# A change to a kernel

A Trainium2 kernel in raw Bass. Each change is traced through the code before it is run; then its result is given, and at the end why.

## The inputs

From the reference program:

~~~python
kernel_name = 'mk_seq_postln_d1_jaxref_r4_2d740a'
_drawn_inputs = setup_inputs
def setup_inputs(seed: int=0):
    np.random.seed(seed)
    _w = jnp.asarray
    def _L0_attn_setup():
        import jax, jax.numpy as jnp
        import numpy as np
        B, T, C = (2, 512, 512)
        NH, NKV, HD = (16, 8, 64)
        SOFTCAP = 50.0
        ROPE_BASE = 10000.0
        def _rotate_half(x):
            x1, x2 = (x[..., :x.shape[-1] // 2], x[..., x.shape[-1] // 2:])
            return jnp.concatenate((-x2, x1), axis=-1)
        def _rope_cos_sin(t, head_dim, dtype):
            inv_freq = 1.0 / ROPE_BASE ** (jnp.arange(0, head_dim, 2, dtype=jnp.int32).astype(jnp.float32) / head_dim)
            pos = jnp.arange(t, dtype=jnp.float32)
            freqs = pos[:, None] * inv_freq[None, :]
            emb = jnp.concatenate((freqs, freqs), axis=-1)
            return (jnp.cos(emb).astype(dtype)[None, None], jnp.sin(emb).astype(dtype)[None, None])
        key = jax.random.key(seed)
        ks = jax.random.split(key, 5)
        s = 0.02
        return {'X': jax.random.normal(ks[0], (B, T, C), dtype=jnp.float32), 'Wq': jax.random.normal(ks[1], (C, NH * HD), dtype=jnp.float32) * s, 'Wk': jax.random.normal(ks[2], (C, NKV * HD), dtype=jnp.float32) * s, 'Wv': jax.random.normal(ks[3], (C, NKV * HD), dtype=jnp.float32) * s, 'Wo': jax.random.normal(ks[4], (NH * HD, C), dtype=jnp.float32) * s}
    _L0_attn_in = _L0_attn_setup()
    def _L0_ffn_setup():
        import jax, jax.numpy as jnp
        import numpy as np
        EPS = 1e-07
        def per_token_quant_int8(x, eps=EPS):
            absmax = jnp.max(jnp.abs(x), axis=-1, keepdims=True)
            scale = jnp.maximum(absmax, eps) / 127.0
            q = jnp.clip(jnp.round(x / scale), -128, 127).astype(jnp.int8)
            return (q, scale)
        key = jax.random.key(seed)
        k1, k2, k3, k4 = jax.random.split(key, 4)
        B, S, IN, OUT = (4, 1024, 512, 512)
        x = jax.random.normal(k1, (B, S, IN), dtype=jnp.float32)
        weight = jax.random.randint(k2, (OUT, IN), -127, 128, dtype=jnp.int32).astype(jnp.int8)
        w_scale = jax.random.uniform(k3, (OUT, 1), dtype=jnp.float32) * 0.01 + 0.0001
        bias = jax.random.normal(k4, (OUT,), dtype=jnp.float32)
        return {'x': x, 'weight': weight, 'w_scale': w_scale, 'bias': bias}
    _L0_ffn_in = _L0_ffn_setup()
    _d = {'L0_attn_X': _L0_attn_in['X'], 'L0_attn_Wq': _L0_attn_in['Wq'], 'L0_attn_Wk': _L0_attn_in['Wk'], 'L0_attn_Wv': _L0_attn_in['Wv'], 'L0_attn_Wo': _L0_attn_in['Wo'], 'L0_ffn_weight': _L0_ffn_in['weight'], 'L0_ffn_w_scale': _L0_ffn_in['w_scale'], 'L0_ffn_bias': _L0_ffn_in['bias']}
    _x0 = _d['L0_attn_X']
    _d['L0_attn_X'] = jax.random.normal(jax.random.fold_in(jax.random.key(seed), 1), (4, 1024, 512), dtype=_x0.dtype)
    del _x0
    return _d
def setup_inputs(seed=0):
    import zlib
    import numpy as np
    out = dict(_drawn_inputs(seed))
    spreads = {}
    factors = {'L0_attn_Wq': 8.0, 'L0_attn_Wk': 8.0}
    for name, (base, spread) in spreads.items():
        noise = np.random.default_rng([zlib.crc32(name.encode()), seed]).standard_normal(out[name].shape)
        drawn = base * np.exp(spread * noise) if base else spread * noise
        out[name] = jnp.asarray(drawn.astype(out[name].dtype))
    for name, factor in factors.items():
        out[name] = (out[name] * factor).astype(out[name].dtype)
    return out
~~~

## The kernel

This version passes the check below. Parts that the changes do not touch are left out, as marked.

~~~python
from contextlib import ExitStack
import numpy as np
import concourse.bass as bass
from concourse import mybir
ALU = mybir.AluOpType
ACT = mybir.ActivationFunctionType
F32 = mybir.dt.float32
F32R = mybir.dt.float32r
BF16 = mybir.dt.bfloat16
F16 = mybir.dt.float16
I8 = mybir.dt.int8
I32 = mybir.dt.int32
AX_X = mybir.AxisListType.X
P = 128
NH, NKV, HD = 16, 8, 64
# ... lines 16 to 34 left out
):
    B, T, C = X.shape
    NT = T // P
    KC = C // P
    REP = NH // NKV
    KO = NH * HD // P
# ... lines 41 to 43 left out
    UB = 4
    U = UB * B
# ... lines 46 to 51 left out
    assert (T, C, REP, HD, KC, NT) == (1024, 512, 2, 64, 4, 8)
# ... lines 53 to 85 left out
    y_scratch = nc.dram_tensor("y_scratch", [G, VJ, KO, REP * GQ], F32, kind="Internal").ap()
    r_scratch = nc.dram_tensor("r_scratch", [2, G, KO * REP * GQ], F32, kind="Internal").ap()
# ... lines 88 to 90 left out
    with ExitStack() as ctx:
        place = {}
        def sb(name, shape, dt=F32):
            place[name] = (nc.sbuf_base + 31) // 32 * 32
            return ctx.enter_context(nc.sbuf_tensor(name, shape, dt))
        def over(name, base, shape, dt, skip=0):
            return nc.alloc_sbuf_tensor_at(name, shape, dt, offset=place[base] + skip)
        def sem(name):
            return ctx.enter_context(nc.semaphore(name))
        KB = 1024
        xT = sb("xT", [P, 2, KC, T], F32R)
        x_raw = over("x_raw", "xT", [P, KC, T], F32, skip=4 * KC * T)
        v = sb("v", [P, NT, VW], F32R)
        qk = sb("qk", [P, 2, 2, 4, T], F32R)
# ... lines 105 to 108 left out
        w_ring = sb("w_ring", [P, 4, 2, KC, P], F32R)
# ... lines 110 to 114 left out
        probs = sb("probs", [P, PRING, T])
        prob_lo = over("prob_lo", "probs", [P, PRING, T], F32R)
        w_v0 = over("w_v0", "probs", [P, 2, KC, C], F32R)
        raw_v = over("raw_v", "probs", [P, KC, C], F32, skip=8 * KB)
        prob_hi = sb("prob_hi", [P, HRING, T], F32R)
        z = over("z", "prob_hi", [P, 2, T], F32)[:, :, 0:C]
        q16 = over("q16", "prob_hi", [P, C], BF16, skip=4 * C)
        q16T = over("q16T", "prob_hi", [P, KC, P], BF16, skip=6 * C)
        f16 = over("f16", "prob_hi", [P, C], F16, skip=4 * (T + C))
        work = sb("work", [P, 2, 2, T])
        work_r = over("work_r", "work", [P, 2, 2, T], F32R)
        rows = over("rows", "work", [P, KO * P], F32R)
        last_tiles = over("last_tiles", "work", [P, 2, C], F32)
        y_raw = over("y_raw", "work", [P, YRING, KO, P], F32, skip=4 * KB)
        y_lo = over("y_lo", "work", [P, YRING, KO, P], F32R, skip=4 * KB)
        y_hi = [over("y_hi0", "probs", [P, KO, P], F32R, skip=12 * KB),
                over("y_hi1", "prob_hi", [P, KO, P], F32R, skip=8 * KB)]
        tables = over("tables", "work", [P, 2, NT, 4, HD // 2], F32)
        cosT = sb("cosT", [P, T])
        sinT = sb("sinT", [P, T])
        x_in = sb("x_in", [P, XRING, C])
        sums = over("sums", "x_in", [P, 2, 512], F32)
        table_rows = over("table_rows", "x_in", [P, 2, NT, HD // 2], F32)
        ffn_raw = over("ffn_raw", "x_in", [P, KC, C // 4], I32, skip=2 * KB)
        ffn_wT = sb("ffn_wT", [P, KC, C], BF16)
# ... lines 140 to 146 stand in the diff
        stats = sb("stats", [P, 2, 6])
        mv = sb("mv", [P, 2, 2])
        veps = sb("veps", [P, 2])
        rstd = sb("rstd", [P, 2])
        shift = sb("shift", [P, 2])
        minus_half = sb("minus_half", [P, 1])
        round_up = sb("round_up", [P, 1])
        round_down = sb("round_down", [P, 1])
        eps = sb("eps", [P, 1])
        amax = sb("amax", [P, 2])
        in_scale = sb("in_scale", [P, 4])
        inv_scale = sb("inv_scale", [P, 1])
        blocks = probs[:, :, :].rearrange("p a (h c) -> p (a h) c", h=2)
        FFN_BLOCK = (2, 4, 5)
        q_big = blocks[:, 3, :]
        ps = ctx.enter_context(nc.psum_tensor("ps", [P, 8, 512], F32))
        SPREAD_BANK, PV_BANK, PROJ_BANK = 2, 4, 6
        scores = ps[:, 0:4, :].rearrange("p (a h) c -> p a (h c)", a=2)
        q16_ps = ps[:, PV_BANK, 0:C // 2].bitcast(BF16)
        ffn_ps = ps[:, PV_BANK + 1, :]
        xT_loaded = [sem(f"xT_loaded{u}") for u in range(XU)]
        wv_raw_in = [sem(f"wv_raw_in{n}") for n in range(2)]
        wk_raw_in = sem("wk_raw_in")
        wq_raw_in = sem("wq_raw_in")
# ... lines 171 to 202 left out
        xT_hi = sem("xT_hi")
        xT_lo = sem("xT_lo")
        v_summed = sem("v_summed")
        v_hi_done = sem("v_hi_done")
        v_lo_done = sem("v_lo_done")
        projected = sem("projected")
        proj_read = sem("proj_read")
        rotated = sem("rotated")
        rope_hi = sem("rope_hi")
        rope_lo = sem("rope_lo")
        k_put = [[sem(f"k_put{n}{i}") for i in range(2)] for n in range(2)]
        q_put = [[[sem(f"q_put{n}{f}{i}") for i in range(2)] for f in range(2)] for n in range(2)]
        scored = sem("scored")
        capped = sem("capped")
        exped = sem("exped")
        masked = sem("masked")
        rounded = sem("rounded")
        low_done = sem("low_done")
        pv_done = sem("pv_done")
        sums_kept = sem("sums_kept")
        sums_put = [sem(f"sums_put{n}") for n in range(2)]
        div_loaded = [sem(f"div_loaded{c}") for c in range(G)]
        div_stored = [sem(f"div_stored{c}") for c in range(G)]
        inverse_done = sem("inverse_done")
# ... lines 227 to 232 stand in the diff
        rows_spread = sem("rows_spread")
        y_loaded = [sem(f"y_loaded{n}") for n in range(YRING)]
        y_scaled = sem("y_scaled")
        y_hi_done = sem("y_hi_done")
        y_lo_done = sem("y_lo_done")
        o_done = sem("o_done")
        x1_done = sem("x1_done")
        stat1 = sem("stat1")
        mv1 = sem("mv1")
        veps1 = sem("veps1")
        rstd1 = sem("rstd1")
        shift1 = sem("shift1")
        z_done = sem("z_done")
        amax_done = sem("amax_done")
        floor_done = sem("floor_done")
        inv_done = sem("inv_done")
        q_big_done = sem("q_big_done")
        q_done = sem("q_done")
        q_turned = sem("q_turned")
        qT_ready = sem("qT_ready")
        acc_done = sem("acc_done")
        scaled = sem("scaled")
        biased = sem("biased")
        x2_done = sem("x2_done")
# ... lines 257 to 263 left out
        def rows_upto(b, t):
            return b * NT + t + 1
# ... lines 266 to 289 left out
        def place_of(m, x):
            return (3 * m + x) % 2
        def wait_put(eng, m, x):
            for i in range(2):
                if x == 0:
                    eng.wait_ge(k_put[m % 2][i], k_puts_upto(m))
                else:
                    eng.wait_ge(q_put[m % 2][x - 1][i], q_puts_upto(m))
# ... lines 298 to 311 left out
        def rows_at(t):
            return 32 * (t % 2)
        def spread_bank(b, t):
            return PROJ_BANK if (b, t) == (B - 1, 0) else SPREAD_BANK
# ... lines 316 to 319 left out
        def chunk_at(b, u, s, steps):
            m = UB * b + u + 1
            if s in steps and m < U and not between(m, steps.index(s)):
# ... lines 323 to 348 left out
        def put(eng, m, x):
# ... lines 350 to 360 left out
            parts = work_r[:, place_of(m, x), :, :].bitcast(F32)
            for i in range(2):
# ... lines 363 to 367 left out
                else:
                    cols = slice((x - 1) * HT, x * HT)
                    for r in range(REP):
                        h = REP * i + r
# ... lines 372 to 377 left out
        def _(sp):
            def load_x_turned(b, u):
                sp.dma_start(x_raw[:, :, u * XW:(u + 1) * XW], x_cols[b, u]).then_inc(xT_loaded[u], 16)
            def load_x(b, t):
                if t >= XRING:
                    sp.wait_ge(x1_done, rows_upto(b, t - XRING))
                sp.dma_start(x_in[:, t % XRING, :], x_rows[b, t]).then_inc(x_loaded[t % XRING], 16)
            def load_y(b, t):
                if t >= YRING:
                    sp.wait_ge(o_done, rows_upto(b, t - YRING))
                for h in range(REP):
                    n0 = h * GQ + t % 2 * P
                    sp.dma_start(y_raw[h * HD:(h + 1) * HD, y_place(t), :, :], y_scratch[t // 2, 0:HD, :, n0:n0 + P]
                                 ).then_inc(y_loaded[t % YRING], 16)
            def load_div(b, c):
                n = groups_upto(b, NKV - 1, c)
                sp.wait_ge(sums_put[0], 16 * ((n + 1) // 2))
                sp.wait_ge(sums_put[1], 16 * (n // 2))
                sp.dma_start(div[:, c, :], y_scratch[c, ONE].rearrange("j n -> (j n)").rearrange("(p n) -> p n", p=P)
                             ).then_inc(div_loaded[c], 16)
            def store_inverse(b, c):
                sp.wait_ge(inverse_lo, divs_upto(b, c))
                for part in range(2):
                    sp.dma_start(r_scratch[part, c].rearrange("(p n) -> p n", p=P),
# ... lines 402 to 408 stand in the diff
                    sp.dma_start(rows[r0:r0 + REP, :].rearrange("h (k n) -> h k n", k=KO).bitcast(F32),
                                 r_scratch[part, t // 2].rearrange("(k h t n) -> t h k n", k=KO, h=REP, t=2)[t % 2]
                                 ).then_inc(rows_loaded[t % 2], 16)
            def ask_wk(m):
                if m >= 1:
                    sp.wait_ge(wk_hi_done, m)
                if m >= 2:
                    sp.wait_ge(wq_lo_done, m)
                sp.dma_start((raw_k1 if m else raw_k0)[:, :, :],
                             Wk.rearrange("(k p) n -> p k n", p=P)[:, :, m * P:(m + 1) * P]).then_inc(wk_raw_in, 16)
            def ask_wq(m):
                if m >= 1:
                    sp.wait_ge(wk_lo_done, m + 1)
                    sp.wait_ge(wq_hi_done, m)
                sp.dma_start((raw_q1 if m else raw_q0)[:, :, :],
                             Wq.rearrange("(k p) n -> p k n", p=P)[:, :, 2 * m * P:2 * (m + 1) * P]
                             ).then_inc(wq_raw_in, 16)
            def keep_wk(m):
                sp.wait_ge(wk_lo_done, m + 1)
                sp.dma_start(w_scratch[:, m * UW:m * UW + UW // 3],
                             w_ring[:, 0, :, :, :].rearrange("p w k n -> p (w k n)").bitcast(F32)).then_inc(wk_kept, 16)
            def keep_wq(m):
                sp.wait_ge(wq_lo_done, m + 1)
                sp.dma_start(w_scratch[:, m * UW + UW // 3:(m + 1) * UW],
                             w_ring[:, 1:3, :, :, :].rearrange("p x w k n -> p (x w k n)").bitcast(F32)
# ... lines 434 to 453 left out
                sp.dma_start(w_v[:, :, :, :].rearrange("p w k n -> p (w k n)")[:, cols].bitcast(F32),
                             wv_scratch[:, cols]).then_inc(wv_loaded, 16)
            def put_sums(b, j, c):
                n = groups_upto(b, j, c)
                slot = (n - 1) % 2
                sp.wait_ge(sums_kept, n)
                if b >= 1 and (j, c) == (0, 0):
                    for s in range(YRING):
                        sp.wait_ge(y_loaded[s], 2 * ring_upto(b - 1, NT - 1 - (NT - 1 - s) % YRING, YRING))
                    for d in div_loaded:
                        sp.wait_ge(d, 16 * b)
                sp.dma_start(y_scratch[c, :, j, :], sums[0:VJ, slot, :]).then_inc(sums_put[slot], 16)
            load_x_turned(0, 0)
            for n in range(2):
                ks = slice(n * KC // 2, (n + 1) * KC // 2)
                sp.dma_start(raw_v[:, ks, :], Wv.rearrange("(k p) n -> p k n", p=P)[:, ks, :]).then_inc(wv_raw_in[n], 16)
            load_x_turned(0, 1)
            ask_wk(0)
            for n, table in enumerate((rope_cos, rope_sin)):
                sp.dma_start(table_rows[:, n, :, :], table.rearrange("(t p) c -> p t c", p=P)).then_inc(tables_in, 16)
            load_x_turned(0, 2)
            load_x_turned(0, 3)
            ask_wq(0)
            sp.dma_start(wo_raw[:, :, :], Wo.rearrange("(k p) n -> p k n", p=P)).then_inc(wo_raw_in, 16)
# ... lines 478 to 484 stand in the diff
                         ).then_inc(wv_stored, 16)
            ask_wk(1)
            keep_wk(0)
            keep_wq(0)
            put(sp, 0, 0)
            put(sp, 0, 1)
            ask_wq(1)
            put(sp, 0, 2)
            keep_wk(1)
            sp.wait_ge(wo_hi_done, 4)
            sp.dma_start(wo_scratch[:, 0:KO * C], wo[:, 0, :, :].rearrange("p k n -> p (k n)").bitcast(F32)
                         ).then_inc(wo_stored, 16)
            sp.wait_ge(wo_lo_done, 4)
            sp.dma_start(wo_scratch[:, KO * C:2 * KO * C], wo[:, 1, :, :].rearrange("p k n -> p (k n)").bitcast(F32)
                         ).then_inc(wo_stored, 16)
            for b in range(B):
                last = min(UB * b + UB, U - 1)
                for u in range(UB):
                    m = UB * b + u + 1
                    for s in range(2 * NS):
                        g = u * 2 * NS + s
                        if at := group_in(b, g):
                            put_sums(b, *at)
                        if b == 0 and s == 4 and u < UB - 1:
# ... lines 509 to 514 left out
                        if s == 3 and m % UB and UB <= m + 1 < U:
                            sp.wait_ge(projected, chunks_upto(m, 0))
                            load_wk(m + 1)
                        if u == UB - 1 and s == 6 and m < U:
# ... lines 519 to 525 left out
                        if s == turns(b, u, 0, 0, 12)[2] and m < U:
# ... lines 527 to 533 left out
                            elif UB <= m + 1 < U:
# ... lines 535 to 544 left out
                        if u == UB - 1 and s == 15:
                            wait_put(sp, last, 1 if b + 1 < B else 2)
# ... lines 547 to 554 left out
                wait_put(sp, last, 2)
                load_rows(b, 0)
                load_rows(b, 1)
                store_inverse(b, 1)
                sp.wait_ge(scored, scores_upto(b, NB - 1))
                sp.dma_start(wo[:, 1, :, :].rearrange("p k n -> p (k n)").bitcast(F32),
                             wo_scratch[:, KO * C:2 * KO * C]).then_inc(wo_lo_loaded, 16)
                put_sums(b, NKV - 1, G - 2)
                if b + 1 < B:
                    load_div(b, 2)
                    put_sums(b, NKV - 1, G - 1)
                    load_div(b, 3)
                    load_y(b, 2)
                    for t in range(XRING):
                        load_x(b, t)
                    load_rows(b, 2)
                    load_rows(b, 3)
                else:
                    load_y(b, 2)
                    load_div(b, 2)
                    load_x(b, 0)
                    load_rows(b, 2)
                    put_sums(b, NKV - 1, G - 1)
                    load_rows(b, 3)
                    load_div(b, 3)
                    load_x(b, 1)
                for t in range(NT):
                    if t < 2:
                        store_inverse(b, t + 2)
                    if t + YRING < NT:
                        load_y(b, t + YRING)
                    if t + XRING < NT:
                        load_x(b, t + XRING)
                    if t + 4 < NT:
                        load_rows(b, t + 4)
                    if t == 1 and b + 1 < B:
                        sp.wait_ge(v_summed, rows_upto(b + 1, NT - 1))
                        sp.dma_start(w_scale[:, :], ffn_w_scale.rearrange("n a -> (a n)").partition_broadcast(P)
                                     ).then_inc(w_scale_loaded, 16)
                        sp.dma_start(bias[:, :], ffn_bias.partition_broadcast(P)).then_inc(bias_loaded, 16)
                        load_wk(UB * b + UB + 1)
                        load_wq(UB * b + UB + 1)
        @block.tensor
        def _(pe):
            def project(m, x, lo, hi):
                b = m // UB
                bank = chunk_bank(m, x)
                if lo == 0:
                    pe.wait_ge(xT_lo, parts_upto(b, XU - 1 if x == 2 else XU // 2 - 1))
                    if x == 0:
                        if m == 1:
                            pe.wait_ge(v_lo_done, rows_upto(0, NT - 1))
                        if m < UB:
                            pe.wait_ge(wk_lo_done, m + 1)
                        else:
                            pe.wait_ge(wk_loaded, 16 * (m - UB + 1))
                    elif m < UB:
                        pe.wait_ge(wq_lo_done, m + 1)
                    else:
                        pe.wait_ge(wq_loaded, 16 * (m - UB + 1))
                    if m > 0:
                        pe.wait_ge(proj_read, chunks_upto(m, x) - 1)
                        if m % UB == 1 and m > 1:
# ... lines 618 to 621 left out
                for at, (n, k, w, a) in list(enumerate(products))[lo:hi]:
# ... lines 623 to 625 left out
                    mm = nc.tensor.matmul(ps[:, bank + n, :], w_ring[:, slot, w, k, :],
                                          xT[:, a, k, half * HT:(half + 1) * HT],
                                          start=(k == w == a == 0), stop=(k == KC - 1 and w == 1))
                if hi == len(products):
                    mm.then_inc(projected, 1)
            def project_v(b, t):
# ... lines 632 to 641 left out
                for k in range(KC):
                    if (b, t) == (0, 0) and k % 2 == 0:
                        pe.wait_ge(wv_lo_done, k // 2 + 1)
                    for a, w in ((0, 0), (0, 1), (1, 0)):
                        mm = nc.tensor.matmul(ps[:, v_bank(b, t), :], xT[:, a, k, t * P:(t + 1) * P],
                                              weights[:, w, k, :],
                                              start=(k == a == w == 0), stop=(k == KC - 1 and a == 1))
                mm.then_inc(v_summed, 1)
            def turn_tables():
                pe.wait_ge(const_made, 3)
                pe.wait_ge(tables_spread, 1)
                for n, bank in enumerate((PV_BANK, 2)):
                    for t in range(NT):
                        mm = nc.tensor.transpose(ps[:, bank + t // 4, t % 4 * P:(t % 4 + 1) * P],
                                                 tables[:, n, t, :, :].rearrange("p r d -> p (r d)"), ident[:, :])
                    mm.then_inc(tables_turned, 1)
            def score(b, g):
# ... lines 659 to 673 left out
                for c, kt, col, q0, w in strips(s):
                    keys = slice(kt * P, (kt + 1) * P)
                    for part in (0, 1):
                        mm = nc.tensor.matmul(
                            scores[:, g % 2, col:col + REP * w].rearrange("p (h q) -> p h q", h=REP),
                            qk[:, n % 2, i, 3 - part, keys], qk[:, n % 2, i, 0:REP, q0:q0 + w],
                            start=(part == 0), stop=(part == 1))
                mm.then_inc(scored, 1)
            def weigh(b, g):
# ... lines 683 to 687 left out
                for c, kt, col, q0, w in strips(s):
                    first = (c, kt) == ((c, 0) if c % 2 == 0 else (c, 2 * c + 1))
                    if first and (j, c) == (0, 0) and b >= 1:
                        pe.wait_ge(qT_ready, rows_upto(b - 1, NT - 1))
                    if first and (j, c) == (0, 1) and b >= 1:
                        pe.wait_ge(scaled, rows_upto(b - 1, NT - 1))
                    if first and (j, c) < (0, 2) and b == 0:
                        pe.wait_ge(proj_read, chunks_upto(0, 2))
                    if first and (j, c) >= (0, 2):
                        pe.wait_ge(sums_kept, groups_upto(b, j, c) - 2)
                    for low, width, p in ((0, VJ, prob_hi), (0, VJ, prob_lo), (1, HD, prob_hi)):
                        v0 = V_LO + HD * j if low else VJ * j
                        sums_ps = ps[0:width, PV_BANK + c % 2, :].rearrange("p (h q) -> p h q", h=REP)
                        at = hi_place(g) if p is prob_hi else prob_place(g)
                        mm = nc.tensor.matmul(
                            sums_ps[:, :, GQ - w:GQ], v[:, kt, v0:v0 + width],
                            p[:, at, col:col + REP * w].rearrange("p (h q) -> p h q", h=REP),
                            start=(first and not low and p is prob_hi), stop=True, skip_group_check=True)
                mm.then_inc(pv_done, 1)
            def spread_rows(b, t):
                if t == 0:
                    pe.wait_ge(spread_ready, 48)
                    if b + 1 == B:
                        pe.wait_ge(proj_read, chunks_upto(U - 1, 2))
                    else:
                        pe.wait_ge(capped, scores_upto(b, NB - 1))
                else:
                    pe.wait_ge(y_scaled, rows_upto(b, t - 1))
                    if t == 1:
# ... lines 717 to 724 stand in the diff
                products = [(k, a, w) for k in range(KO) for a, w in ((0, 0), (0, 1), (1, 0))]
                products.sort(key=lambda p: p[1] if t else (p[2], p[1]))
                if lo == (2 * KO if t else KO):
                    pe.wait_ge(y_lo_done, rows_upto(b, t))
                if lo == 0:
                    pe.wait_ge(y_hi_done, rows_upto(b, t))
                    if t == 0:
                        pe.wait_ge(wo_hi_loaded, b * 16 + 16)
                    if t >= 2:
                        pe.wait_ge(x1_done, rows_upto(b, t - 2))
                    elif b + 1 < B:
                        pe.wait_ge(v_lo_done, rows_upto(b + 1, NT - 2 + t))
                    else:
                        pe.wait_ge(proj_read, chunks_upto(U - 1, 2))
                if t == 0 and lo == 2 * KO:
                    pe.wait_ge(wo_lo_loaded, b * 16 + 16)
                for n, (k, a, w) in list(enumerate(products))[lo:hi]:
                    mm = nc.tensor.matmul(bank, (y_lo[:, y_place(t), k, :] if a else y_hi[t % 2][:, k, :]),
                                          wo[:, w, k, :], start=(n == 0), stop=(n == 3 * KO - 1))
                if hi == 3 * KO:
                    mm.then_inc(o_done, 1)
            def turn_q(b, t):
                pe.wait_ge(q_done, rows_upto(b, t))
                if t == 0:
                    pe.wait_ge(sums_kept, groups_upto(b, NKV - 1, G - 1))
                for k in range(KC):
                    mm = nc.tensor.transpose(q16_ps[:, k * P:(k + 1) * P], q16[:, k * P:(k + 1) * P], ident16[:, :])
                mm.then_inc(q_turned, 1)
            def linear(b, t):
# ... lines 754 to 758 left out
                for k in range(KC):
                    mm = nc.tensor.matmul(ffn_ps, q16T[:, k, :], ffn_wT[:, k, :], start=(k == 0), stop=(k == KC - 1))
                mm.then_inc(acc_done, 1)
# ... lines 762 to 824 left out
        def _(act):
# ... lines 826 to 843 left out
            def split_wo(n):
                if n == 0:
                    act.wait_ge(wo_raw_in, 16)
                rows = slice(2 * n, 2 * n + 2)
                nc.scalar.activation(wo[:, 0, rows, :], wo_raw[:, rows, :], ACT.Copy).then_inc(wo_hi_done, 1)
            def round_v(b, t):
# ... lines 850 to 852 left out
                nc.scalar.activation(v_high(t), ps[:, v_bank(b, t), :].rearrange("p (j d) -> p j d", j=NKV),
                                     ACT.Copy).then_inc(v_hi_done, 1)
            def keep_tables():
                for n, (table, bank) in enumerate(((cosT, PV_BANK), (sinT, 2))):
                    act.wait_ge(tables_turned, n + 1)
                    nc.scalar.activation(table[:, :], ps[:, bank:bank + 2, :].rearrange("p a c -> p (a c)"),
                                         ACT.Copy).then_inc(tables_kept, 1)
            def round_rope(m, x):
                act.wait_ge(rotated, chunks_upto(m, x))
                place = place_of(m, x)
# ... lines 863 to 887 left out
            def keep_sums(b, j, c):
# ... lines 889 to 898 left out
                nc.scalar.activation(sums[0:VJ, slot, :], ps[0:VJ, PV_BANK + c % 2, :], ACT.Copy).then_inc(sums_kept, 1)
# ... lines 900 to 1035 left out
        def _(dve):
# ... lines 1037 to 1041 left out
            def split_v(b, t):
                dve.wait_ge(v_hi_done, rows_upto(b, t))
                nc.vector.tensor_tensor(v[:, t, V_LO:VW].rearrange("p (j d) -> p j d", j=NKV),
                                        ps[:, v_bank(b, t), :].rearrange("p (j d) -> p j d", j=NKV),
# ... lines 1046 to 1064 left out
            def rope_work(m, x):
                return [work[:, place_of(m, x), n, :].rearrange("p (a c) -> p a c", a=2) for n in range(2)]
            def turn_keys(m, step):
                turned, crossed = rope_work(m, 0)
                halves = ps[:, chunk_bank(m, 0):chunk_bank(m, 0) + 2, :]
# ... lines 1070 to 1079 left out
            def turn_queries(m, x):
                rope_ready(m, x)
                turned, crossed = rope_work(m, x)
                halves = ps[:, chunk_bank(m, x):chunk_bank(m, x) + 2, :]
# ... lines 1084 to 1090 left out
                nc.vector.tensor_tensor(turned[:, 0, :], turned[:, 0, :], crossed[:, 0, :], ALU.subtract)
                nc.vector.tensor_tensor(turned[:, 1, :], turned[:, 1, :], crossed[:, 1, :],
                                        ALU.add).then_inc(rotated, 1)
            def rope_low(m, x):
                dve.wait_ge(rope_hi, chunks_upto(m, x))
                place = place_of(m, x)
                nc.vector.tensor_tensor(work_r[:, place, 0, :], work[:, place, 0, :],
                                        work_r[:, place, 1, :].bitcast(F32), ALU.subtract).then_inc(rope_lo, 1)
            def round_probs(b, g):
                if MASKS[g % NS]:
                    dve.wait_ge(masked, masks_upto(b, g))
                else:
                    dve.wait_ge(exped, scores_upto(b, g))
                if g >= HRING:
                    dve.wait_ge(pv_done, scores_upto(b, g - HRING))
                elif b >= 1:
                    dve.wait_ge((o_done, acc_done, x2_done)[g], rows_upto(b - 1, NT - 1))
                    if g == 1:
                        dve.wait_ge(rounded, scores_upto(b, 0))
                        dve.wait_ge(x2_done, rows_upto(b - 1, NT - 2))
                nc.vector.tensor_copy(prob_hi[:, hi_place(g), :], probs[:, prob_place(g), :]).then_inc(rounded, 1)
            def low_probs(b, g):
                dve.wait_ge(rounded, scores_upto(b, g))
                nc.vector.tensor_tensor(prob_lo[:, prob_place(g), :], probs[:, prob_place(g), :],
                                        prob_hi[:, hi_place(g), :].bitcast(F32), ALU.subtract).then_inc(low_done, 1)
# ... lines 1116 to 1121 stand in the diff
                dve.wait_ge(inverse_done, divs_upto(b, c))
                if divs_upto(b, c) > 1:
                    before = divs_upto(b, c) - 2
                    dve.wait_ge(div_stored[before % G], 32 * (before // G + 1))
                nc.vector.tensor_copy(inverse[:, 0, :], div[:, c, :]).then_inc(inverse_hi, 1)
                dve.wait_ge(inverse_hi, divs_upto(b, c))
                nc.vector.tensor_tensor(inverse[:, 1, :], div[:, c, :], inverse[:, 0, :].bitcast(F32),
                                        ALU.subtract).then_inc(inverse_lo, 1)
            def scale_y(b, t):
                dve.wait_ge(rows_spread, rows_upto(b, t))
                dve.wait_ge(y_loaded[t % YRING], 2 * ring_upto(b, t, YRING))
                row = y_raw[:, y_place(t), :, :].rearrange("p k n -> p (k n)")
                nc.vector.tensor_tensor(row, ps[:, spread_bank(b, t):spread_bank(b, t) + 2, :].rearrange("p a c -> p (a c)"), row,
                                        ALU.mult).then_inc(y_scaled, 1)
            def residual1(b, t):
                dve.wait_ge(o_done, rows_upto(b, t))
                dve.wait_ge(x_loaded[t % XRING], ring_upto(b, t, XRING))
                if t >= 4:
                    dve.wait_ge(x2_done, rows_upto(b, t - 4))
                nc.vector.tensor_tensor(row_tile(t), ps[:, PROJ_BANK + t % 2, :], x_in[:, t % XRING, :],
                                        ALU.add).then_inc(x1_done, 1)
                dve.wait_ge(x1_done, rows_upto(b, t))
                if t >= 1:
                    dve.wait_ge(shift1, rows_upto(b, t - 1))
# ... lines 1146 to 1166 left out
            def rescale(b, t):
                dve.wait_ge(acc_done, rows_upto(b, t))
                if t == 0:
                    dve.wait_ge(w_scale_loaded, bias_upto(b))
                if t >= NT - 2:
                    dve.wait_ge(rows_spread, rows_upto(b, NT - 1))
                elif t >= FRING:
                    dve.wait_ge(out_stored[t % FRING], stores_upto(b, t - FRING))
                nc.vector.scalar_tensor_tensor(out=ffn_tile(t), in0=ffn_ps,
                                               scalar=in_scale[:, t % 4:t % 4 + 1], in1=w_scale[:, :],
                                               op0=ALU.mult, op1=ALU.mult).then_inc(scaled, 1)
            def stats2(b, t):
                dve.wait_ge(x2_done, rows_upto(b, t))
                if t >= 1:
                    dve.wait_ge(shift2, rows_upto(b, t - 1))
                nc.vector.bn_stats(stats[:, 1, :], ffn_tile(t)).then_inc(stat2, 1)
                dve.wait_ge(stat2, rows_upto(b, t))
                dve.sem_inc(wait_passed, 1)
                nc.vector.bn_aggr(mv[:, 1, :], stats[:, 1, :]).then_inc(mv2, 1)
            def residual2(b, t):
                dve.wait_ge(scaled, rows_upto(b, t))
                dve.wait_ge(bias_loaded, bias_upto(b))
                dve.wait_ge(x2_done, rows_upto(b, t - 1))
                nc.vector.tensor_tensor(f16[:, :], ffn_tile(t), bias[:, :], ALU.add).then_inc(biased, 1)
# ... lines 1191 to 1197 stand in the diff
                                  ).then_inc(ones_set, 1)
            split_x(0, 0)
            for n in range(2):
                dve.wait_ge(wv_hi_done, n + 1)
                ks = slice(n * KC // 2, (n + 1) * KC // 2)
                nc.vector.tensor_tensor(w_v0[:, 1, ks, :], raw_v[:, ks, :], w_v0[:, 0, ks, :].bitcast(F32),
                                        ALU.subtract).then_inc(wv_lo_done, 1)
            split_x(0, 1)
            split_x(0, 2)
            split_v(0, 0)
            split_x(0, 3)
            for t in range(1, 4):
                split_v(0, t)
            rope_read(0, 0)
            rope_low(0, 0)
            rope_read(0, 1)
            split_v(0, 4)
            rope_low(0, 1)
            split_v(0, 5)
            rope_read(0, 2)
            rope_low(0, 2)
            split_v(0, 6)
            split_v(0, 7)
            dve.wait_ge(wv_stored, 16)
            for b in range(B):
                more = b + 1 < B
                for u in range(UB):
                    for s in range(2 * NS):
                        g = u * 2 * NS + s
                        if b >= 1 and u == 0 and s in (4, 5):
                            turn_keys(UB * b + 1, s - 4)
# ... lines 1229 to 1234 stand in the diff
                        if b >= 1 and g == 3:
                            stats2(b - 1, NT - 1)
                        if b >= 1 and g == 4:
                            shift_by(b - 1, NT - 1, 1, rstd2, shift2)
                        if at := chunk_at(b, u, s, turns(b, u, 6, 11, 15)):
                            rope_low(*at)
                        if more and (part := part_at(u, s)) is not None:
                            split_x(b + 1, part)
# ... lines 1243 to 1248 stand in the diff
                        split_v(b + 1, t)
                scale_y(b, 0)
                if more:
                    split_v(b + 1, 4)
                    split_v(b + 1, 5)
                scale_y(b, 1)
                if more:
                    split_v(b + 1, 6)
                    split_v(b + 1, 7)
                invert(b, 2)
                for t in range(1, NT):
                    residual1(b, t - 1)
                    if t == 1:
                        invert(b, 3)
                    if t >= 4:
                        shift_by(b, t - 4, 1, rstd2, shift2)
                    if t >= 3:
                        rescale(b, t - 3)
                    shift_by(b, t - 1, 0, rstd1, shift1)
                    if t + 1 < NT:
                        scale_y(b, t + 1)
                    find_scale(b, t - 1)
                    if t >= 3:
                        stats2(b, t - 3)
# ... lines 1273 to 1296 left out
        def _(pool):
# ... lines 1298 to 1307 left out
            def split_wo(n):
                pool.wait_ge(wo_hi_done, n + 1)
                rows = slice(2 * n, 2 * n + 2)
                nc.gpsimd.tensor_tensor(wo[:, 1, rows, :], wo_raw[:, rows, :], wo[:, 0, rows, :].bitcast(F32),
# ... lines 1312 to 1325 left out
                pool.wait_ge(y_hi_done, rows_upto(b, t))
                nc.gpsimd.tensor_tensor(y_lo[:, y_place(t), :, :], y_raw[:, y_place(t), :, :],
                                        y_hi[t % 2][:, :, :].bitcast(F32), ALU.subtract).then_inc(y_lo_done, 1)
            def inverse_std(b, t, n, mv_done, eps_done, done, used):
                pool.wait_ge(mv_done, rows_upto(b, t))
                if t >= 1:
                    pool.wait_ge(used, rows_upto(b, t - 1))
                nc.gpsimd.tensor_tensor(veps[:, n:n + 1], mv[:, n, 1:2], eps[:, :], ALU.add).then_inc(eps_done, 1)
                pool.wait_ge(eps_done, rows_upto(b, t))
                nc.gpsimd.tensor_tensor(rstd[:, n:n + 1], veps[:, n:n + 1], minus_half[:, :],
                                        ALU.pow).then_inc(done, 1)
            def residual2(b, t):
                pool.wait_ge(scaled, rows_upto(b, t))
                if t == 0:
                    pool.wait_ge(bias_loaded, bias_upto(b))
                if t >= 1:
                    pool.wait_ge(x2_done, rows_upto(b, t - 1))
                nc.gpsimd.tensor_tensor(f16[:, :], ffn_tile(t), bias[:, :], ALU.add).then_inc(biased, 1)
                pool.wait_ge(biased, rows_upto(b, t))
                nc.gpsimd.tensor_tensor(ffn_tile(t), f16[:, :], row_tile(t), ALU.add).then_inc(x2_done, 1)
            nc.gpsimd.memset(minus_half[:, :], -0.5).then_inc(const_zero, 1)
            nc.gpsimd.memset(eps[:, :], LN_EPS).then_inc(const_zero, 1)
            nc.gpsimd.memset(round_up[:, :], ROUND).then_inc(rounds_set, 1)
            nc.gpsimd.memset(round_down[:, :], -ROUND).then_inc(rounds_set, 1)
            nc.gpsimd.memset(ident[:, :], 0.0).then_inc(const_zero, 1)
# ... lines 1351 to 1356 stand in the diff
                                        pattern=[[-1, P]], channel_multiplier=1).then_inc(const_made, 1)
            nc.gpsimd.affine_select(out=spread_f32[0:REP, :], in_=spread_f32[0:REP, :], compare_op=ALU.is_ge, fill=0.0,
                                    base=0, pattern=[[1, P]], channel_multiplier=-HD).then_inc(spread_made, 1)
            pool.wait_ge(spread_made, 1)
            nc.gpsimd.affine_select(out=spread_f32[0:REP, :], in_=spread_f32[0:REP, :], compare_op=ALU.is_ge, fill=0.0,
                                    base=HD - 1, pattern=[[-1, P]], channel_multiplier=HD).then_inc(spread_made, 1)
            split_wk(0)
            pool.wait_ge(tables_in, 32)
            nc.gpsimd.tensor_copy(tables[:, :, :, :, :].rearrange("p n t r d -> p (n t) r d"),
                                  table_rows[:, :, :, :].rearrange("p n t d -> p (n t) d").unsqueeze(2)
                                  .broadcast_to([P, 2 * NT, 4, HD // 2])).then_inc(tables_spread, 1)
            split_wq(0)
            pool.wait_ge(ffn_raw_in, 16)
            nc.gpsimd.tensor_copy(ffn_wT[:, :, :].rearrange("p k c -> p (k c)"),
                                  ffn_raw[:, :, :].rearrange("p k c -> p (k c)").bitcast(I8)).then_inc(ffn_cast, 1)
            split_wo(0)
            split_wo(1)
            split_wk(1)
            split_wo(2)
            split_wo(3)
            for b in range(B):
                for u in range(UB):
                    for s in range(2 * NS):
                        g = u * 2 * NS + s
                        if not at_end(b, u, s):
# ... lines 1382 to 1416 left out
def kernel(**inputs):
# ... lines 1418 to 1424 left out
    B, T, C = X.shape
# ... lines 1426 to 1432 left out
~~~

## The check

Each version is built for the chip and then run in the instruction-level simulator with its race detector on. The run must end, and the outputs must be finite and agree with the reference within bounds. A version can fail by a data race, a semaphore race, a deadlock, NaN or inf, wrong values, a read of memory that it has not written, or a refusal by the build. The simulator fills memory that was never written with NaN and refuses most reads of bytes that still belong to an earlier tile.

## Change 1, to the kernel above

~~~diff
--- before.py
+++ after.py
@@ -140,7 +140,7 @@
         div = sb("div", [P, G, P // G])
         ident = over("ident", "div", [P, P], F32)
         inverse = sb("inverse", [P, 2, P // G], F32R)
-        spread = sb("spread", [P, P], F32R)
+        spread = sb("spread", [P, 2, P], F32R)
         spread_f32 = over("spread_f32", "prob_hi", [P, P], F32)
         ident16 = sb("ident16", [P, P], BF16)
         one = sb("one", [P, 1])
@@ -227,6 +227,8 @@
         inverse_hi = sem("inverse_hi")
         inverse_lo = sem("inverse_lo")
         spread_made = sem("spread_made")
+        spread_clear = sem("spread_clear")
+        rows_clear = sem("rows_clear")
         spread_set = sem("spread_set")
         spread_ready = sem("spread_ready")
         rows_loaded = [sem(f"rows_loaded{n}") for n in range(2)]
@@ -402,7 +404,9 @@
                                  inverse[:, part, :].bitcast(F32)).then_inc(div_stored[c], 16)
             def load_rows(b, t):
                 sp.wait_ge(div_stored[t // 2], 32 * (b + 1))
-                if t >= 2:
+                if t < 2:
+                    sp.wait_ge(rows_clear, b + 1)
+                else:
                     sp.wait_ge(rows_spread, rows_upto(b, t - 2))
                 for part in range(2):
                     r0 = rows_at(t) + REP * part
@@ -478,7 +482,8 @@
             sp.dma_start(ffn_raw[:, :, :], ffn_weight_T.rearrange("(k p) c -> p k c", p=P)).then_inc(ffn_raw_in, 16)
             sp.wait_ge(spread_set, 1)
             for r0 in (REP, 32, 32 + REP):
-                sp.dma_start(spread[r0:r0 + REP, :].bitcast(F32), spread[0:REP, :].bitcast(F32)).then_inc(spread_ready, 16)
+                sp.dma_start(spread[r0:r0 + REP, r0 // 32, :].bitcast(F32), spread[0:REP, 0, :].bitcast(F32)
+                             ).then_inc(spread_ready, 16)
             sp.wait_ge(wv_hi_done, 2)
             sp.wait_ge(wv_lo_done, 2)
             sp.dma_start(wv_scratch[:, :], w_v0[:, :, :, :].rearrange("p w k n -> p (w k n)").bitcast(F32)
@@ -717,8 +722,8 @@
                         pe.wait_ge(capped, scores_upto(b, NB - 1))
                 pe.wait_ge(rows_loaded[t % 2], 32 * (b * NT // 2 + t // 2 + 1))
                 for e in range(2):
-                    mm = nc.tensor.matmul(ps[:, spread_bank(b, t) + e, :], spread[rows_at(t):rows_at(t) + 2 * REP, :],
-                                          rows[rows_at(t):rows_at(t) + 2 * REP, e * 512:(e + 1) * 512], start=True, stop=True)
+                    mm = nc.tensor.matmul(ps[:, spread_bank(b, t) + e, :], spread[:, t % 2, :],
+                                          rows[:, e * 512:(e + 1) * 512], start=True, stop=True)
                 mm.then_inc(rows_spread, 1)
             def project_out(b, t, lo, hi):
                 bank = ps[:, PROJ_BANK + t % 2, :]
@@ -1116,6 +1121,12 @@
             def probs_of(b, g):
                 round_probs(b, g)
                 low_probs(b, g)
+            def clear_rows(b):
+                last = min(UB * b + UB, U - 1)
+                for x in range(3):
+                    if place_of(last, x) == 0:
+                        wait_put(dve, last, x)
+                nc.vector.memset(rows[:, :].bitcast(F32), 0.0).then_inc(rows_clear, 1)
             def invert(b, c):
                 dve.wait_ge(div_loaded[c], 16 * (b + 1))
                 nc.vector.reciprocal(div[:, c, :], div[:, c, :]).then_inc(inverse_done, 1)
@@ -1191,7 +1202,8 @@
                 dve.wait_ge(biased, rows_upto(b, t))
                 nc.vector.tensor_tensor(ffn_tile(t), f16[:, :], row_tile(t), ALU.add).then_inc(x2_done, 1)
             dve.wait_ge(spread_made, 2)
-            nc.vector.tensor_copy(spread[0:REP, :], spread_f32[0:REP, :]).then_inc(spread_set, 1)
+            dve.wait_ge(spread_clear, 1)
+            nc.vector.tensor_copy(spread[0:REP, 0, :], spread_f32[0:REP, :]).then_inc(spread_set, 1)
             dve.wait_ge(const_made, 3)
             nc.vector.tensor_copy(v[:, :, 0:V_LO].rearrange("p t (j e) -> p t j e", e=VJ)[:, :, :, ONE:VJ],
                                   one[:, :].unsqueeze(1).unsqueeze(1).broadcast_to([P, NT, NKV, 1])
@@ -1229,6 +1241,7 @@
                         elif at := chunk_at(b, u, s, turns(b, u, 3, 8, 12)):
                             rope_read(*at)
                         if (b, u, s) == (B - 1, UB - 1, 15):
+                            clear_rows(b)
                             invert(b, 0)
                         if g >= 1 and not at_end(b, u, s - 1):
                             probs_of(b, g - 1)
@@ -1243,6 +1256,7 @@
                 probs_of(b, NB - 1)
                 if more:
                     invert(b, 0)
+                    clear_rows(b)
                 invert(b, 1)
                 if more:
                     for t in range(4):
@@ -1351,6 +1365,7 @@
             nc.gpsimd.memset(ident16[:, :], 0.0).then_inc(const_zero, 1)
             nc.gpsimd.memset(one[:, :], 1.0).then_inc(const_made, 1)
             nc.gpsimd.memset(spread_f32[0:REP, :], 1.0).then_inc(const_zero, 1)
+            nc.gpsimd.memset(spread[:, :, :].bitcast(F32), 0.0).then_inc(spread_clear, 1)
             pool.wait_ge(const_zero, 5)
             for i in (ident, ident16):
                 nc.gpsimd.affine_select(out=i[:, :], in_=i[:, :], compare_op=ALU.not_equal, fill=1.0, base=0,
~~~

### Trace

1. The hunks, in order.
   - `spread` grows from [P, P] to [P, 2, P] F32R, 512 bytes more per partition.
   - Two semaphores are added, `spread_clear` and `rows_clear`.
   - `load_rows`: for t < 2 it now waits `rows_clear` >= b+1; for t >= 2 it keeps `rows_spread`.
   - The three startup copies of `spread` go to plane `r0 // 32`.
   - `spread_rows`: both matmul operands go from 4 partitions to all 128, with `spread[:, t % 2, :]` and `rows[:, ...]`.
   - DVE gains `clear_rows(b)`, a memset of `rows` after put waits.
   - The DVE copy into `spread` waits `spread_clear` and writes plane 0.
   - `clear_rows` is called at (B-1, UB-1, 15) before `invert(b, 0)`, and for other b after `invert(b, 0)`.
   - Pool gains a memset of `spread`.

2. Space and operands. The growth is 512 bytes per partition, and the total cannot be formed from the printed lines. The Pool memset targets SBUF, which GpSimd may write. The matmul is K=128, M=128, N=512 into one bank per e, so the output fits the 512-column rule that the Trainium skill's PSUM page gives. Both operands start at partition 0. Nothing here stops the build on what is printed.

3. Is every byte of `spread` written before PE reads it? Pool's memset increments `spread_clear`. DVE waits `spread_clear` >= 1 and `spread_made` >= 2, then writes partitions 0-1 of plane 0 and increments `spread_set`. SP waits `spread_set` and copies: r0=2 to plane 0 partitions 2-3, r0=32 to plane 1 partitions 32-33, r0=34 to plane 1 partitions 34-35. The three increments make 48, and PE has `pe.wait_ge(spread_ready, 48)`, the full count. `const_zero` still receives five increments (minus_half, eps, ident, ident16, spread_f32) against `wait_ge(const_zero, 5)`. This closes on the 48 wait.

4. Values. `rows_at(t)` is 0 for even t and 32 for odd t. Even t uses plane 0, nonzero only on partitions 0-3. Odd t uses plane 1, nonzero only on 32-35. The other parity's rows are multiplied by zero. With finite data the sum equals the former one, so the arithmetic itself is sound.

5. Does `clear_rows` overwrite work still being read? `rows` is KO*P = 1024 floats, 4 KiB at the base of `work`, which is place 0, n=0. For b=0, last=4 and (12+x)%2 is 0 for x=0 and 2; both puts are awaited. The same holds for last=8 and 12. For b=3, last=15, and (45+x)%2 is 0 only for x=1; that put is awaited. Chunks 0 and 2 of m=15 sit in place 1. The y ring begins 4 KiB further on, so it does not overlap. The waits in the `for x in range(3)` loop close this.

6. Can the clear deadlock? For b<3, DVE runs `invert(b, 0)` first, so an SP wait on `inverse_lo` for c=0 does not depend on the clear. SP reaches `wait_put(sp, last, 2)` before `load_rows(b, 0)`, so the put awaited by DVE precedes the SP wait on `rows_clear`. For b=3 the clear needs only the x=1 put, and SP waits at s=15 for x=2, already issued by then. The exact put lines are left out, but the printed lines show no cycle. `rows_clear` reaches b+1 once per batch, matching the wait.

7. Is the clear ordered against the loads? `load_rows(b, 0)` and `load_rows(b, 1)` both wait `rows_clear` >= b+1, and later loads follow on SP. The previous batch's `rows` loads were consumed before rope work reused the area. This also closes.

8. The widened read, first trip: b=0, t=0. SP issues `load_rows(b, 0)`, two DMAs into partitions 0-1 and 2-3 incrementing `rows_loaded[0]`. It then issues `load_rows(b, 1)`, two DMAs into 32-33 and 34-35 incrementing `rows_loaded[1]`. PE waits `rows_loaded[t % 2]` for 32*(0+0+1)=32, that is only `rows_loaded[0]`. It then reads `rows[:, e * 512:(e + 1) * 512]`, which includes partitions 32-35. Does anything order the t=1 DMAs against this read? The other waits at t=0 are `spread_ready` and `capped` (or `proj_read`), neither of which follows from those DMAs. `load_rows(b, 1)` waits only `div_stored[0]` and `rows_clear`, not `rows_spread`. The DMA page of the Trainium skill says completion is known only from a DMA's own full semaphore count, not from queue order. The matmul can therefore read partitions 32-35 while the DMA writes them. Before the change the t=0 matmul read `rows[0:4]` only, and the two parities were disjoint.

9. A middle trip: t=1 and the load for t=2. `load_rows(b, 2)` waits `rows_spread >= rows_upto(b, 0)`, meaning t=0's matmuls have finished. It writes partitions 0-3. PE's t=1 matmuls now read partitions 0-3 too, having waited for `y_scaled` of row 0, `rows_loaded[1]` and, at t == 1, something on lines left out. Nothing makes the load for 2 wait for `rows_spread` of row 1. Conversely, t=1 waits no count of `rows_loaded[0]` that covers the load for 2. The pair is unordered in both directions.

10. The last trips: `load_rows(b, 7)` waits `rows_spread` of row 5 and writes partitions 32-35, while the matmul of t=6 reads them and waits only `rows_loaded[0]`. This is the same defect. For t=7 nothing is loaded afterwards. The zero weights hide the effect on values but do not remove the access.

11. Weighing. The initialisation of `spread`, the clear and its placement hold up. The full-height read of `rows` conflicts with the other parity's DMA, first at b=0, t=0 against `load_rows(b, 1)`, and again around each later load. Values would likely stay right, since the stale or half-written words are finite and meet zero weights, so wrong values or NaN are not the expected result. The forecast is that the race detector reports an unordered SBUF access on `rows` between an SP DMA write and a PE read.

Verdict before the run: it fails with a data race (chance of passing: 4 in 100).

### Result

The version failed with a data race.

~~~text
RaceCondition: Single-core race (core 0)
READ(rows_67) without proper synchronization with prior op WRITE(rows_67) that updates rows_loaded1 to 16, but this READ only waited on rows_loaded1 >= 0. The prior op is SDMA packets on HWDGE queue of SP (qSPDynamicHW) engines 0,1 (#183 on engine 0).
Prior Instruction I-382 :  SP DMACopy wait:S[rows_clear]>=1 out=[dt.float32@rows_67_set+32768:[[1024, 2], [128, 8], [1, 128]]] in=[dt.float32@r_scratch_set+128:[[256, 2], [512, 8], [1, 128]]] queue=qSPDynamicHW mode=Copy oob_is_err=True cce_op=AluOpType.bypass single_packet=False ant_dge_precooked=True  update:S[rows_loaded1]+=16
Current Instruction I-2948 :  PE Matmult wait:S[rows_loaded0]>=32 out=[dt.float32@ps_set+1024:[[4096, 128], [1, 512]]] in=[dt.float32r@rows_67_set:[[1024, 128], [1, 512]], dt.float32r@spread_set:[[256, 128], [1, 128]]] start_tensor_calc=True stop_tensor_calc=True tile_size=(128, 128) tile_position=(0, 0) 
~~~

## Trying a fix

Steps 8 to 10 found it. `I-382` is the `load_rows(b, 1)` write at row 32 (offset 32768); `I-2948` is the t=0 matmul over 128 partitions, holding `rows_loaded0` >= 32 and nothing on `rows_loaded1`. Both directions between parities need ordering.

~~~diff
--- before.py
+++ after.py
@@ -408,5 +408,5 @@
                     sp.wait_ge(rows_clear, b + 1)
                 else:
-                    sp.wait_ge(rows_spread, rows_upto(b, t - 2))
+                    sp.wait_ge(rows_spread, rows_upto(b, t - 1))
                 for part in range(2):
                     r0 = rows_at(t) + REP * part
@@ -574,12 +574,10 @@
                         load_x(b, t)
                     load_rows(b, 2)
-                    load_rows(b, 3)
                 else:
                     load_y(b, 2)
                     load_div(b, 2)
                     load_x(b, 0)
+                    put_sums(b, NKV - 1, G - 1)
                     load_rows(b, 2)
-                    put_sums(b, NKV - 1, G - 1)
-                    load_rows(b, 3)
                     load_div(b, 3)
                     load_x(b, 1)
@@ -591,6 +589,6 @@
                     if t + XRING < NT:
                         load_x(b, t + XRING)
-                    if t + 4 < NT:
-                        load_rows(b, t + 4)
+                    if t + 3 < NT:
+                        load_rows(b, t + 3)
                     if t == 1 and b + 1 < B:
                         sp.wait_ge(v_summed, rows_upto(b + 1, NT - 1))
@@ -722,4 +720,6 @@
                         pe.wait_ge(capped, scores_upto(b, NB - 1))
                 pe.wait_ge(rows_loaded[t % 2], 32 * (b * NT // 2 + t // 2 + 1))
+                if t == 0:
+                    pe.wait_ge(rows_loaded[1], 32 * (b * NT // 2 + 1))
                 for e in range(2):
                     mm = nc.tensor.matmul(ps[:, spread_bank(b, t) + e, :], spread[:, t % 2, :],
~~~

The t=0 matmul waits both first loads; each later load waits for the preceding tile's `rows_spread`, so no write meets a full-height read. Loads move one tile later in SP's program, leaving its `rows_spread` waits on rows 1 to 5 where they were. DVE runs `residual1(b, t)` before `scale_y(b, t + 2)`, so the later load should form no cycle. Left-out PE order and `load_wk` waits could still deadlock, or another `rows` conflict may surface. Space is unchanged; passing looks likely. Chance of passing: 80 in 100.

The patched version passed the check.

The run confirms that the rows race is gone and that the left-out PE order and `load_wk` waits, which the try left open, make no deadlock in the simulator; the patched version was not run on a chip. The patch cures the fault and keeps the 128-partition operands. It gives up overlap: a tile's load can no longer run beside the preceding tile's spread matmuls. No hunk was tested alone.

## Why change 1 failed

The rule: each reader must be ordered after the completion of every DMA whose bytes it touches, and the next write after the last reader. The Trainium skill's DMA page gives the full count as the sign of that completion. Before the change the narrow slices, partitions 0-3 and 32-35, kept the parities apart, so one semaphore per parity was enough.

On a chip harm is unlikely (not run). The racing rows meet exact zeros in `spread[:, t % 2, :]`, the cleared or loaded words are finite, and the row's own partitions are waited for.

The trace in hindsight. Step 8 decided it, and the message names its pair. Recounted and holding: the place parity for `last` 4, 8, 12 and 15 in step 5, five `const_zero` increments and 48 on `spread_ready` in step 3, and in steps 9 and 10 the loads for rows 2 and 7 against matmuls 1 and 6.

Step 9 is wrong that the wait at t == 1 is on lines left out: the diff prints it as `pe.wait_ge(capped, scores_upto(b, NB - 1))`. It orders no load of `rows`, so the race that step 9 finds stands. Step 6 leans on left-out put lines, and step 7's claim that earlier loads "were consumed before rope work" is asserted, not traced. The patched version keeps the clear and its placement and passes, which settles those doubts for the simulator. The later-row races of steps 9 and 10 were not reported; the patched version orders them too, by making each load from row 2 on wait for the preceding row's `rows_spread`.

To carry over. When a matmul operand is widened over partitions that zero weights cancel, list every DMA that writes the added partitions. Check a full-count wait before the read and a release wait before the next write, in a buffer shared by parity.
